# A change to a kernel

A Trainium2 kernel in raw Bass. Each change is traced through the code before it is run; then its result is given, and at the end why.

## The inputs

From the reference program:

~~~python
kernel_name = 'mk_gps_d1_gnn_r8_88e38e'
~~~

The reference program's inputs, by name, type and shape:

~~~text
x: float32 [6250, 256]
src: int32 [200000]
dst: int32 [200000]
L0_gnn_W1: float32 [256, 128]
L0_gnn_b1: float32 [128]
L0_gnn_W2: float32 [128, 1]
L0_gnn_b2: float32 [1]
L0_mix_kln_weight: float32 [8, 1, 32]
L0_mix_kln_bias: float32 [8, 1, 32]
L0_mix_vln_weight: float32 [8, 1, 32]
L0_mix_vln_bias: float32 [8, 1, 32]
L0_ffn_router_w1: float32 [256, 128]
L0_ffn_router_b1: float32 [128]
L0_ffn_router_w2: float32 [128, 6]
L0_ffn_router_b2: float32 [6]
L0_ffn_expert_w1: float32 [6, 256, 256]
L0_ffn_expert_b1: float32 [6, 256]
L0_ffn_expert_w2: float32 [6, 256, 256]
L0_ffn_expert_b2: float32 [6, 256]
L0_ffn_expert_w3: float32 [6, 256, 256]
L0_ffn_expert_b3: float32 [6, 256]
~~~

## The kernel

This version passes the check below. Parts that the changes do not touch are left out, as marked.

~~~python
from contextlib import ExitStack
import numpy as np
import concourse.bass as bass
from concourse import mybir
ALU = mybir.AluOpType
ACT = mybir.ActivationFunctionType
AX = mybir.AxisListType
F32 = mybir.dt.float32
I32 = mybir.dt.int32
U32 = mybir.dt.uint32
P = 128
NODES, DIM = 6250, 256
EDGES = 200000
HID = 128
HEADS = 8
HEAD_DIM = DIM // HEADS
EXPERTS = 6
HALVES = DIM // P
LN_EPS = 1e-5
HEAD_EPS = 1e-5
BLOCKS = -(-NODES // P)
LAST_ROWS = NODES - (BLOCKS - 1) * P
ROW = DIM + 1
LEVELS = 18
COLS = -(-EDGES // P**2) * P
HALF = 2**LEVELS // P // 2
TAIL = COLS - HALF
TURNED = 7
LAG = 2
STATS_AFTER = ((2, 0), (3, 0))
FRONT_FIRST = (1, 6)
FRONT_AT = {(8, 6): (6, 7), (9, 6): (7, 9), (10, 6): (9, 10), (11, 10): (10, 11), (11, 6): (11, 13), (12, 11): (13, 14),
            (12, 6): (14, 15), (13, 12): (15, 16), (13, 6): (16, 18), (14, 13): (18, 19), (14, 6): (19, 20), (15, 14): (20, 22)}
FRONT_END = ((15, 6), (16, 15), (16, 6))
GATED_AT = {(17, 16): (0, 24), (17, 6): (24, 49)}
MIX_AT = {(18, 17): (0, 5), (18, 6): (5, 8)}
MIX_AFTER = {2: 8, 8: 9, 14: 10, 20: 11, 26: 12}
MIX_FIRST = 8
MIX_TILES = 4
MIX_BATCHES = -(-BLOCKS // MIX_TILES)
Y_SLOTS = 4
LOAD_ROWS = 125
LOAD_COLS = EDGES // LOAD_ROWS
DST_BITS = 13
DST_MASK = 2**DST_BITS - 1
BLOCK_SHIFT = DST_BITS + 7
KEY_BASE = 0x38000000
PAD_KEY = float(np.array([KEY_BASE | (BLOCKS * P) << DST_BITS], np.int32).view(np.float32)[0])
CHUNKS = -(-EDGES // P)
TILES = COLS // P
GROUP = 16
GROUPS_PER_BLOCK = 2
STEPS_PER_BLOCK = GROUP * GROUPS_PER_BLOCK
STEPS = STEPS_PER_BLOCK * BLOCKS
assert STEPS >= CHUNKS
SHARED = 2
SHARED_AT = BLOCKS + 1
CUT_ROUNDS = -(-(CHUNKS + BLOCKS - 1) // STEPS_PER_BLOCK)
CUT_STEPS = CUT_ROUNDS * STEPS_PER_BLOCK
assert COLS >= CUT_STEPS + STEPS_PER_BLOCK and COLS >= STEPS + STEPS_PER_BLOCK
PLACES = 8
SUM_BANKS = 4
assert STEPS_PER_BLOCK % SUM_BANKS == 0
BANK = 512
PICKS = 3
RUNS = ((0, 4), (4, 8), (8, 12), (12, GROUP))
NORM_PIECES = 10
def pieces(first, second, third, **others):
    places = dict(first=first, second=second, third=third, add=[at + 1 for at in third], **others)
    assert first[-1] < places["move"] and places["begin"] < min(places["add"][0], places["norm"] + 4)
    assert max(places["add"][-1], places["share"] + 1) <= places["spread"] < STEPS_PER_BLOCK
    return places
BESIDE = pieces([5 * e for e in range(EXPERTS)], [5 * e + 2 for e in range(EXPERTS)], [5 * e + 4 for e in range(EXPERTS)],
                gates=1, bias=2, begin=3, norm=6, root=12, turn=18, router=20, logits=22, peak=24, probs=26, top=27, index=28,
                share=29, move=30, spread=31)
ALONE = pieces([0, 1, 4, 8, 12, 16], [2, 5, 9, 13, 17, 20], [6, 10, 14, 18, 21, 23],
               gates=0, bias=1, begin=2, norm=0, root=7, turn=10, router=12, logits=14, peak=16, probs=18, top=19, index=20,
               share=21, move=17, spread=24)
def splits(level):
    return level not in (TURNED, LEVELS - 1, LEVELS)
def exchanges_before(level, bit):
    return level * (level - 1) // 2 + level - 1 - bit
def has_lone(bit, half):
    return distance(bit) >= P and bit >= TURNED and half == (bit < LEVELS - 1)
def stored_pairs(bit, half):
    if half == 0:
        return 0, HALF
    return HALF, COLS if bit < TURNED or distance(bit) < P else HALF + TAIL // (2 * P) * 2 * P
def instructions(level, bit, half):
    if bit == LEVELS - 1:
        return 2 if half == 0 else 1
    both_signs = bit == level - 1 and splits(level) and not (half == 1 and 4 * distance(bit) > TAIL and bit >= TURNED)
    return (4 if both_signs else 2) + has_lone(bit, half)
def instructions_before(level, bit, half):
    return sum(instructions(k, b, half) for k in range(1, level + 1) for b in range(k) if k < level or b > bit)
def turns_before(level, bit):
    if level <= TURNED:
        return 0
    return 2 * (level - TURNED - 1) + (2 if bit < TURNED else 1)
def is_after_turn(level, bit):
    return level > TURNED and bit in (level - 1, TURNED - 1)
def distance(bit):
    return 2**bit if bit < TURNED else 2 ** (bit - TURNED)
assert HALF // 2 < TAIL < HALF // 2 + 2 * P
def gps_layer(nc, a, out, y_table, kept_keys):
    with ExitStack() as ctx:
        def sb(name, shape, dt=F32):
            return ctx.enter_context(nc.sbuf_tensor(name, shape, dt))
        def sem(name):
            return ctx.enter_context(nc.semaphore(name))
# ... lines 111 to 122 left out
        N_FIELDS = 6
# ... lines 124 to 141 left out
        gathered = gath_mem[:, 0:GROUP * ROW].rearrange("p (s n) -> p s n", s=GROUP)
        onehot = sort_mem[:, :].rearrange("p (s n) -> p s n", s=STEPS_PER_BLOCK)
        used = [0]
        def early(n):
            at = used[0]
            used[0] += n
            assert used[0] <= (SHARED_AT + SHARED) * ROW
            return acc_mem[:, at:at + n]
        def slots(t, n=2):
            return t.rearrange("p (s n) -> p s n", s=n)
# ... lines 152 to 165 left out
        def after(n):
            at = late[0]
            late[0] += n
            assert late[0] <= HALVES * BLOCKS * P
            return feat_mem[:, at:at + n]
# ... lines 171 to 193 left out
        step_idx = sb("step_idx", [P, STEPS_PER_BLOCK], U32)
        front_at = [2 * COLS]
        def in_front(n):
            at = front_at[0]
            front_at[0] += n
            assert front_at[0] <= GROUP * ROW
            return gath_mem[:, at:at + n]
# ... lines 201 to 209 left out
        exp_sum, top, top_i, top_f, top_w = after(2), after(8), after(8).bitcast(U32), after(2), after(4)
        gate_1, gate_2, gates = (after(EXPERTS) for _ in range(3))
        probs = sb("probs", [P, 8])
        counts = after(8)[0:BLOCKS, :]
        turned = ctx.enter_context(nc.psum_tensor("turned", [P, 4 * BANK], F32))
        front = ctx.enter_context(nc.psum_tensor("front", [P, 4 * BANK], F32))
        def bank(i):
            return front[:, i * BANK:(i + 1) * BANK]
# ... lines 218 to 251 left out
        S = {name: sem(name) for name in names}
# ... lines 253 to 257 left out
        rows_in = [sem(f"rows_in{i}") for i in range(GROUP)]
        N_CONSTS = 16
        SPREAD_LINKS = 3
        N_SMALL = 13
        N_MIX_LOADS = 6
        FULL = BLOCKS - 1
        PAIRS = FULL // 2
        TABLE_PARTS = ((0, P), (P, HALF), (HALF, COLS))
        X_PARTS = ((0, 21), (21, BLOCKS))
        N_NORM, N_ROUTE = 8, 10
        FFN_LINKS = N_NORM + N_ROUTE
        def sides(t, bit, half):
            if bit == LEVELS - 1:
                return t[:, 0:TAIL].unsqueeze(1), t[:, HALF:COLS].unsqueeze(1)
            if bit == LEVELS - 2 and half == 1:
                return t[:, HALF:HALF + TAIL - HALF // 2].unsqueeze(1), t[:, HALF + HALF // 2:COLS].unsqueeze(1)
            at, to = stored_pairs(bit, half)
            pairs = t[:, at:to].rearrange("p (g t d) -> p g t d", t=2, d=distance(bit))
            return pairs[:, :, 0, :], pairs[:, :, 1, :]
        def lone(t, bit):
            if bit == LEVELS - 1:
                return t[:, TAIL:HALF]
            if bit == LEVELS - 2:
                return t[:, HALF + TAIL - HALF // 2:HALF + HALF // 2]
            return t[:, stored_pairs(bit, 1)[1]:COLS]
        ordered = keys[exchanges_before(LEVELS + 1, LEVELS) % 2]
# ... lines 284 to 286 left out
        def _(sp):
# ... lines 288 to 292 left out
            sp.wait_ge(S["x_zeroed"], 1)
            sp.dma_start(base[0:LAST_ROWS, FULL, :], a["x"][FULL * P:NODES, :]).then_inc(x_loaded[1], 16)
            sp.dma_start(gnn_w1[:, :, :], a["L0_gnn_W1"].rearrange("(h p) n -> p h n", p=P)).then_inc(S["small_loaded"], 16)
            sp.dma_start(gnn_b1[:, :], a["L0_gnn_b1"].rearrange("(p o) -> p o", o=1)).then_inc(S["small_loaded"], 16)
# ... lines 297 to 303 left out
            with nc.allow_non_contiguous_dma(reason="biases and head weights with the feature on the partition, once"):
                for bias, name in ((b1, "L0_ffn_expert_b1"), (b2, "L0_ffn_expert_b2")):
                    for h in range(HALVES):
                        sp.dma_start(bias[:, :, h], a[name][:, h * P:(h + 1) * P].rearrange("e p -> p e")).then_inc(S["small_loaded"], 16)
                for t, name in ((k_col_w, "kln_weight"), (k_col_b, "kln_bias")):
                    for h in range(HALVES):
# ... lines 310 to 314 left out
            with sp.Fori(0, FULL // Y_SLOTS) as i:
                for s in range(Y_SLOTS):
                    sp.wait_ge(S["y_ready"], Y_SLOTS * i + s + 1)
                    sp.dma_start(y_table[bass.ds((Y_SLOTS * i + s) * P, P), :], y_out[:, s, :]).then_inc(y_stored[s], 16)
            sp.wait_ge(S["y_ready"], BLOCKS)
            sp.dma_start(y_table[FULL * P:BLOCKS * P, :], y_out[:, 0, :]).then_inc(y_stored[0], 16)
            for half in range(2):
                sp.wait_ge(sorted_half[half], instructions_before(LEVELS, -1, half))
# ... lines 323 to 327 left out
            def store_all(first):
                with sp.Fori(0, FULL) as b:
                    sp.wait_ge(S["ey_added"], 1 + EXPERTS * (first + b + 1))
                    sp.dma_start(out[bass.ds(b * P, P), :], y_acc).then_inc(S["row_stored"], 16)
                sp.wait_ge(S["ey_added"], 1 + EXPERTS * (first + BLOCKS))
                sp.dma_start(out[FULL * P:NODES, :], y_acc[0:LAST_ROWS, :]).then_inc(S["row_stored"], 16)
                sp.wait_ge(S["row_stored"], 1 + 16 * (first + BLOCKS))
            store_all(0)
            sp.wait_ge(S["flag_ready"], 1)
            sp.wait_ge(S["kept_stored"], 16)
            with sp.If(sp.value_load(late_flag[:, :], min_val=0, max_val=1)):
                sp.wait_ge(S["onehot_ready"], STEPS + GROUP)
                sp.wait_ge(S["sum_ps"], STEPS + STEPS_PER_BLOCK)
                sp.dma_start(ordered, kept_keys).then_inc(S["kept_loaded"], 16)
                store_all(BLOCKS)
        @block.gpsimd
        def _(pool):
            nc.gpsimd.memset(base[:, FULL, :], 0.0).then_inc(S["x_zeroed"], 1)
            nc.gpsimd.iota(row_no[:, :], pattern=[[0, 1]], base=0, channel_multiplier=1).then_inc(S["consts"], 1)
            nc.gpsimd.iota(bound[:, :], pattern=[[1, BLOCKS + 1]], base=0, channel_multiplier=0).then_inc(S["consts"], 1)
# ... lines 348 to 353 left out
            nc.gpsimd.memset(ones[:, :], 1.0).then_inc(S["consts"], 1)
            nc.gpsimd.memset(probs[:, :], -1.0).then_inc(S["consts"], 1)
            nc.gpsimd.memset(minus_half[:, :], -0.5).then_inc(S["consts"], 1)
            nc.gpsimd.memset(minus_one[:, :], -1.0).then_inc(S["consts"], 1)
# ... lines 358 to 382 left out
            nc.gpsimd.tensor_tensor(centre[:, :], centre[:, :], ident[:, :], ALU.add).then_inc(S["consts"], 1)
            pool.nop().then_inc(S["zed_ready"], 1)
            for part, (at, to) in enumerate(X_PARTS):
                mean, variance, scale, shift = x_mean_var[:, at:to, 0], x_mean_var[:, at:to, 1], x_rstd[:, at:to], x_bias[:, at:to]
# ... lines 387 to 440 left out
            pool.wait_ge(S["pool_step"], n + 7 + 3 * HALVES)
            nc.gpsimd.tensor_tensor(kv_a, kv_a, same_head[:, :].unsqueeze(1).broadcast_to([P, HALVES, P]),
                                    ALU.mult).then_inc(S["pool_step"], 1)
            pool.wait_ge(S["pool_step"], n + 8 + 3 * HALVES)
            nc.gpsimd.tensor_scalar(kv_a, kv_a, 1.0 / NODES, None, ALU.mult).then_inc(S["pool_step"], 1)
            pool.wait_ge(S["pool_step"], n + 9 + 3 * HALVES)
            nc.gpsimd.tensor_tensor(kv[:, :, :], kv_a, ident[:, :].unsqueeze(1).broadcast_to([P, HALVES, P]),
                                    ALU.add).then_inc(S["kv_final"], 1)
            pool.wait_ge(S["kv_final"], 1)
            for s in range(Y_SLOTS):
                pool.wait_ge(y_stored[s], 16 * (FULL // Y_SLOTS + (s == 0)))
            nc.gpsimd.memset(acc_mem[:, :], 0.0).then_inc(S["acc_zeroed"], 1)
            def gather_round(i, staged_before):
                for g in range(GROUPS_PER_BLOCK):
                    pool.wait_ge(S["idx_staged"], GROUPS_PER_BLOCK * i + g + 1 + staged_before)
                    for start, end in RUNS:
                        pool.wait_ge(S["sum_ps"], STEPS_PER_BLOCK * i + g * GROUP + end + STEPS_PER_BLOCK - GROUP)
                        pool.nop().then_inc(S["slot_free"], 1)
                        for slot in range(start, end):
                            j = g * GROUP + slot
                            nc.gpsimd.indirect_dma_start(
                                out=gathered[:, slot, :], out_offset=None, in_=y_table,
                                in_offset=bass.IndirectOffsetOnAxis(ap=step_idx[:, j:j + 1], axis=0)).then_inc(rows_in[slot], 16)
            with nc.gpsimd.Fori(0, BLOCKS) as i:
                gather_round(i, 0)
            pool.wait_ge(S["flag_ready"], 1)
            with nc.gpsimd.If(pool.value_load(late_flag[:, :], min_val=0, max_val=1)):
                pool.wait_ge(S["sum_added"], SUM_BANKS + STEPS)
                pool.wait_ge(S["kept_loaded"], 16)
                nc.gpsimd.iota(step_no, pattern=[[1, CUT_STEPS]], base=0, channel_multiplier=0,
                               allow_small_or_imprecise_dtypes=True).then_inc(S["cut_consts"], 1)
                nc.gpsimd.memset(neg_block, -float(P)).then_inc(S["cut_consts"], 1)
                nc.gpsimd.memset(acc_w, float(ROW)).then_inc(S["cut_consts"], 1)
                pool.wait_ge(S["counts_ps"], 1)
                nc.gpsimd.memset(acc_mem[:, :], 0.0).then_inc(S["acc_zeroed"], 1)
                with nc.gpsimd.Fori(0, CUT_ROUNDS) as i:
                    gather_round(i + BLOCKS, 1)
        @block.scalar
        def _(act):
            act.nop().then_inc(S["h1_ready"], HALVES)
            act.nop().then_inc(S["h2_ready"], HALVES)
            act.wait_ge(S["small_loaded"], 16 * N_SMALL)
            act.wait_ge(x_loaded[0], 16)
            act.wait_ge(S["x_norm"], 1)
            def norm(u, tiles):
                act.wait_ge(S["xT_ps"], u)
                for s in range(tiles):
                    act.wait_ge(S["x_norm"], 1)
                    nc.scalar.activation(xs[:, s, :], base[:, 2 * u + s, :], ACT.Identity, bias=x_bias[:, bass.ds(2 * u + s, 1)],
                                         scale=x_rstd[:, bass.ds(2 * u + s, 1)]).then_inc(S["xs_ready"], 1)
            def keep_turned(u, tiles):
                act.wait_ge(S["xT_ps"], u + 1)
                act.wait_ge(S["dev_ps"], u)
                act.wait_ge(S["xT_filed"], u)
                nc.scalar.activation(xsT[:, :, 0:tiles * P], ps_xT[:, :, 0:tiles * P], ACT.Copy).then_inc(S["xT_ready"], 1)
            def file_turned(u, tiles):
                act.wait_ge(S["xT_ready"], u + 1)
                act.wait_ge(S["x_norm"], 1)
                nc.scalar.activation(xnT[:, :, bass.ds(2 * P * u, tiles * P)], xsT[:, :, 0:tiles * P], ACT.Copy).then_inc(S["xT_filed"], 1)
            def front_round(u):
                tiles, next_tiles, far_tiles = (2 if not isinstance(u, int) or u + k < PAIRS else 1 for k in range(3))
# ... lines 502 to 504 left out
                act.wait_ge(S["hid_ps"], u + 1)
                nc.scalar.activation(hid[:, 0:tiles * P], ps_hid[:, 0:tiles * P], ACT.Relu, bias=gnn_b1[:, 0:1]).then_inc(S["hid_ready"], 1)
                following = not isinstance(u, int) or u + 1 <= PAIRS
                if following:
# ... lines 509 to 527 left out
            def finish_front():
                act.wait_ge(S["z_summed"], 1 + PAIRS + 1)
                nc.scalar.activation(kv_a, ps_z[:, :, 0:P], ACT.Copy).then_inc(S["z_copied"], 1)
                nc.scalar.activation(z_sum, ps_z[:, :, P], ACT.Copy).then_inc(S["z_copied"], 1)
                nc.scalar.activation(gate, ps_logit, ACT.Sigmoid, bias=gnn_b2[:, 0:1]).then_inc(S["gate_ready"], 1)
                act.wait_ge(S["z_row_ps"], HALVES)
                nc.scalar.activation(z_row, ps_z_row, ACT.Copy).then_inc(S["z_row_ready"], 1)
            def gated(t):
                s = t % Y_SLOTS
                act.wait_ge(S["y_params"], 2)
                if t >= Y_SLOTS:
                    act.wait_ge(y_stored[s], 16 * (t // Y_SLOTS))
                nc.scalar.activation(y_out[:, s, 0:DIM], base[:, t, :], ACT.Identity, bias=y_bias[:, t:t + 1], scale=y_scale[:, t:t + 1])
                nc.scalar.activation(y_out[:, s, DIM:ROW], gate[:, t:t + 1], ACT.Copy).then_inc(S["y_ready"], 1)
            def keep_mixed(batch):
                at, to = batch * MIX_TILES, min(batch * MIX_TILES + MIX_TILES, BLOCKS)
                act.wait_ge(S["mix_ps"], batch + 1)
                act.wait_ge(S["y_ready"], to)
                nc.scalar.activation(base[:, at:to, :], ps_mix[batch % 2][:, 0:to - at, :], ACT.Copy).then_inc(S["mix_done"], 1)
            def copy_upper(level, bit):
                into = keys[exchanges_before(level, bit) % 2]
                for half in range(2):
                    act.wait_ge(half_turned[half], turns_before(level, bit))
                    if bit == LEVELS - 1 and half == 0:
                        act.nop().then_inc(upper_copied[0], 1)
                    else:
                        nc.scalar.activation(sides(into, bit, half)[1], sides(turned, bit, half)[1], ACT.Copy).then_inc(upper_copied[half], 1)
# ... lines 555 to 568 left out
            def keep_rel(part):
                at, to = TABLE_PARTS[part]
                act.wait_ge(S["fields_ready"], 2 * part + 2)
                nc.scalar.activation(step_rel[:, at:to], step_rel[:, at:to].bitcast(I32), ACT.Copy).then_inc(S["rel_ready"], 1)
            def stage(i, t, g):
                at = slice(g * GROUP, (g + 1) * GROUP)
                act.wait_ge(S["sum_ps"], STEPS_PER_BLOCK * i + GROUP * (g + 1))
                nc.scalar.activation(step_idx[:, at], step_dst[:, bass.ds(STEPS_PER_BLOCK * t + GROUP * g, GROUP)],
                                     ACT.Copy).then_inc(S["idx_staged"], 1)
            def relu(m, slot, ps_done, ps, sb_t, bias, ready):
                act.wait_ge(ps_done, m + 1)
                for h in range(HALVES):
                    nc.scalar.activation(sb_t[:, slot % 2, h, :], ps[:, h, :], ACT.Relu, bias=bias[:, slot, h:h + 1]).then_inc(ready, 1)
            def act_round(i, t, n, steps, experts, lead, mixing=False):
                places = BESIDE if steps else ALONE
                for j in range(STEPS_PER_BLOCK):
# ... lines 585 to 599 left out
                    if lead and j == places["root"]:
                        act.wait_ge(S["x2_var"], n + 2)
                        nc.scalar.activation(rstd[:, 1:2], mean_var[:, 1:2], ACT.Sqrt, bias=ln_eps[:, 0:1]).then_inc(S["x2_std"], 1)
                    if lead and j == places["turn"]:
                        act.wait_ge(S["x2T_ps"], n + 2)
                        nc.scalar.activation(next_T, ps_x2T, ACT.Copy).then_inc(S["x2T_ready"], 1)
                    if lead and j == places["router"]:
                        act.wait_ge(S["router_ps"], n + 2)
                        nc.scalar.activation(router_hid, ps_router, ACT.Relu, bias=router_b1[:, 0:1]).then_inc(S["router_ready"], 1)
                    if lead and j == places["peak"]:
                        act.wait_ge(S["logit_max_ready"], n + 2)
# ... lines 611 to 650 left out
        def _(pe):
            pe.nop().then_inc(S["z_summed"], 1)
            pe.nop().then_inc(S["sum_ps"], STEPS_PER_BLOCK)
            pe.wait_ge(S["consts"], N_CONSTS)
            pe.wait_ge(S["small_loaded"], 16 * N_SMALL)
            pe.wait_ge(S["z_zeroed"], 1)
            def turn_rows(u, tiles):
                pe.wait_ge(S["xs_ready"], 2 * u + tiles)
                pe.wait_ge(S["xT_ready"], u)
                for s in range(tiles):
                    for h in range(HALVES):
                        last = nc.tensor.transpose(ps_xT[:, h, s * P:(s + 1) * P], xs[:, s, h * P:(h + 1) * P], ident[:, :])
                last.then_inc(S["xT_ps"], 1)
            def sum_z(u, tiles):
                pe.wait_ge(S["zed_ready"], 1 + u + 1)
                for s in range(tiles):
                    for h in range(HALVES):
                        part = zed[:, HALVES * s + h, :]
                        last = nc.tensor.matmul(ps_z[:, h, :], part[:, 0:P], part, start=False, stop=False, skip_group_check=True)
                last.then_inc(S["z_summed"], 1)
# ... lines 671 to 705 left out
            def finish_front():
                sum_z(PAIRS, 1)
                pe.wait_ge(S["diag_ready"], HALVES)
                for h in range(HALVES):
                    nc.tensor.matmul(ps_z_row[:, h, :], ones[:, :], diag_sum[:, h, :], start=True, stop=True).then_inc(S["z_row_ps"], 1)
            def mix(batch):
                if batch == 0:
                    pe.wait_ge(S["kv_final"], 1)
                if batch >= 2:
                    pe.wait_ge(S["mix_done"], batch - 1)
                for t in range(batch * MIX_TILES, min(batch * MIX_TILES + MIX_TILES, BLOCKS)):
                    sums = ps_mix[batch % 2][:, t % MIX_TILES, :]
                    nc.tensor.matmul(sums, ident[:, :], base[:, t, :], start=True, stop=False)
                    for h in range(HALVES):
                        last = nc.tensor.matmul(sums[:, h * P:(h + 1) * P], xnT[:, h, t * P:(t + 1) * P], kv[:, h, :],
                                                start=False, stop=(h == 1))
                last.then_inc(S["mix_ps"], 1)
            def turn(level, bit):
                held = keys[exchanges_before(level, bit) % 2]
                for half in range(2):
                    pe.wait_ge(sorted_half[half], instructions_before(level, bit, half))
                    for at in range(half * HALF, COLS if half else HALF, P):
                        last = nc.tensor.transpose(turned[:, at:at + P], held[:, at:at + P], ident[:, :])
                    last.then_inc(half_turned[half], 1)
# ... lines 730 to 741 left out
            for half in range(2):
                pe.wait_ge(sorted_half[half], instructions_before(LEVELS, -1, half))
                for at in range(half * HALF, COLS if half else HALF, P):
                    last = nc.tensor.transpose(turned[:, at:at + P], ordered[:, at:at + P], ident[:, :])
                last.then_inc(S["sorted_turned"], 1)
            pe.wait_ge(S["mix_done"], MIX_FIRST)
            pe.wait_ge(S["place_ready"], 1)
            for c in range(TILES):
                last = nc.tensor.matmul(front[0:1, c * P:c * P + P], place[:, c:c + 1], ident[:, :], start=True, stop=True)
            last.then_inc(S["places_ps"], 1)
            pe.wait_ge(S["fields_ready"], 2 * len(TABLE_PARTS))
            pe.wait_ge(S["marks_ready"], 2)
            nc.tensor.matmul(ps_row_sums, ones[:, :], row_sums, start=True, stop=True).then_inc(S["marks_ps"], 1)
            def step(i, j, marked_before):
                slot, group = j % GROUP, j // GROUP
                for start, end in RUNS:
                    if slot == start:
                        pe.wait_ge(S["onehot_ready"], STEPS_PER_BLOCK * i + group * GROUP + end + marked_before)
                pe.wait_ge(S["sum_added"], STEPS_PER_BLOCK * i + j + 1)
                pe.wait_ge(rows_in[slot], 16 * (GROUPS_PER_BLOCK * i + group + 1))
                nc.tensor.matmul(ps_sum[j % SUM_BANKS], onehot[:, j, :], gathered[:, slot, :], start=True,
                                 stop=True).then_inc(S["sum_ps"], 1)
            def first_layer(n, e):
                m = EXPERTS * n + e
                pe.wait_ge(S["h1_ready"], HALVES * m + HALVES)
                if e == 0:
                    pe.wait_ge(S["this_ready"], n + 1)
                for o in range(HALVES):
                    for h in range(HALVES):
                        last = nc.tensor.matmul(ps_h1[:, o, :], w1[:, e, h, o * P:(o + 1) * P], this_T[:, h, :],
                                                start=(h == 0), stop=(h == 1))
                last.then_inc(S["h1_ps"], 1)
            def second_layer(m, e):
                pe.wait_ge(S["h2_ready"], HALVES * m + HALVES)
                pe.wait_ge(S["h1_ready"], HALVES * m + 2 * HALVES)
                for o in range(HALVES):
                    for h in range(HALVES):
                        last = nc.tensor.matmul(ps_h2[:, o, :], w2[:, e, h, o * P:(o + 1) * P], h1_T[:, e % 2, h, :],
                                                start=(h == 0), stop=(h == 1))
                last.then_inc(S["h2_ps"], 1)
            def third_layer(m, e):
                pe.wait_ge(S["ey_added"], m + 1)
                pe.wait_ge(S["h2_ready"], HALVES * m + 2 * HALVES)
                for h in range(HALVES):
                    last = nc.tensor.matmul(ps_y, h2_T[:, e % 2, h, :], w3[:, e, h, :], start=(h == 0), stop=(h == 1))
                last.then_inc(S["ey_ps"], 1)
            def pe_round(i, n, steps, experts, lead, mixing=False, marked_before=0):
                places = BESIDE if steps else ALONE
                for j in range(STEPS_PER_BLOCK):
                    if steps:
                        step(i, j, marked_before)
                    if mixing and j in MIX_AFTER:
                        mix(MIX_AFTER[j])
                    if experts and j == places["gates"]:
                        pe.wait_ge(S["gates_ready"], n + 1)
                        nc.tensor.transpose(ps_gates_T, gates[:, :], ident[:, :]).then_inc(S["gatesT_ps"], 1)
                    if experts and j == places["bias"]:
                        pe.wait_ge(S["gatesT_ready"], n + 1)
                        nc.tensor.matmul(ps_b3, gates_T, b3[:, :], start=True, stop=True).then_inc(S["b3_ps"], 1)
                    if experts and j in places["first"]:
                        first_layer(n, places["first"].index(j))
                    if experts and j in places["second"]:
                        second_layer(EXPERTS * n + places["second"].index(j), places["second"].index(j))
                    if experts and j in places["third"]:
                        third_layer(EXPERTS * n + places["third"].index(j), places["third"].index(j))
                    if lead and j == places["turn"]:
                        pe.wait_ge(S["x2_norm"], n + 2)
                        pe.wait_ge(S["y_begun"], n + 1)
                        for h in range(HALVES):
                            last = nc.tensor.transpose(ps_x2T[:, h, :], xn2[:, h * P:(h + 1) * P], ident[:, :])
                        last.then_inc(S["x2T_ps"], 1)
                    if lead and j == places["router"]:
                        pe.wait_ge(S["x2T_ready"], n + 2)
                        for h in range(HALVES):
                            last = nc.tensor.matmul(ps_router, router_w1[:, h, :], next_T[:, h, :], start=(h == 0), stop=(h == 1))
                        last.then_inc(S["router_ps"], 1)
                    if lead and j == places["logits"]:
                        pe.wait_ge(S["router_ready"], n + 2)
                        nc.tensor.matmul(ps_l, router_hid, router_w2[:, :], start=True, stop=False)
                        nc.tensor.matmul(ps_l, ones[0:1, :], router_b2[:, :], start=False, stop=True).then_inc(S["logits_ps"], 1)
            pe.wait_ge(S["places_ready"], 1)
            pe.wait_ge(S["flag_step"], 7)
            pe_round(0, -2, True, False, False, mixing=True)
            pe.wait_ge(S["mix_done"], MIX_BATCHES)
            pe_round(1, -1, True, False, True)
            pe.wait_ge(S["weights_loaded"], 16 * 3 * EXPERTS)
            with nc.tensor.Fori(2, BLOCKS) as i:
                pe_round(i, i - 2, True, True, True)
            pe_round(None, BLOCKS - 2, False, True, True)
            pe_round(None, BLOCKS - 1, False, True, False)
            pe.wait_ge(S["flag_ready"], 1)
            with nc.tensor.If(pe.value_load(late_flag[:, :], min_val=0, max_val=1)):
                pe.wait_ge(S["sum_added"], SUM_BANKS + STEPS)
                pe.wait_ge(S["ey_added"], 1 + EXPERTS * BLOCKS)
                pe.wait_ge(S["below_ready"], 4)
                for n, (which, at) in enumerate(((0, 0), (0, 1), (1, 1))):
                    last = nc.tensor.matmul(ps_counts[:, n:n + 1], below[:, which, at:at + BLOCKS], ones[:, 0:1], start=True, stop=True)
                last.then_inc(S["counts_ps"], 1)
                pe.wait_ge(S["counts_ready"], 2)
                nc.tensor.matmul(ps_end, upto[:, :], counts[:, 4:5], start=True, stop=True).then_inc(S["ends_ps"], 1)
                pe.wait_ge(S["past_ready"], 2)
# ... lines 843 to 871 left out
        def _(dve):
            dve.nop().then_inc(S["sum_added"], SUM_BANKS)
            dve.nop().then_inc(S["ey_added"], 1)
            dve.nop().then_inc(S["row_stored"], 1)
            nc.vector.memset(bank(3), 0.0).then_inc(S["z_zeroed"], 1)
            nc.vector.memset(keys[1], PAD_KEY).then_inc(S["key_step"], 1)
# ... lines 878 to 894 left out
            def statistics(part):
                at, to = X_PARTS[part]
                dve.wait_ge(x_loaded[part], 16 * (part + 1))
                dve.wait_ge(S["x_zeroed"], 1)
                per = 7
                with nc.vector.Fori(at // per, to // per) as t:
                    for k in range(per):
                        nc.vector.bn_stats(x_stats[:, per * t + k, :], base[:, per * t + k, :]).then_inc(S["x_stat"], 1)
                dve.wait_ge(S["x_stat"], to)
                for t in range(at, to):
                    nc.vector.bn_aggr(x_mean_var[:, t, :], x_stats[:, t, :]).then_inc(S["x_stats_ready"], 1)
            def exchange(level, bit, half):
# ... lines 907 to 925 left out
                else:
                    runs = lower.shape[1]
                    for r in range(min(runs, len(negated))):
# ... lines 929 to 931 left out
                        for t in range(2):
                            nc.vector.scalar_tensor_tensor(outs[t][:, pick_runs, :], pair[1 - n], -1.0, pair[n], ALU.mult,
                                                           ops[t]).then_inc(sorted_half[t if both else half], 1)
                if has_lone(bit, half):
                    if first and level >= LEVELS - 1:
# ... lines 937 to 950 left out
            def fields(part):
                at, to = TABLE_PARTS[part]
                dve.wait_ge(S["sorted_turned"], 1 if to <= HALF else 2)
                bits = turned[:, at:to].bitcast(I32)
                nc.vector.tensor_scalar(step_dst[:, at:to].bitcast(I32), bits, DST_MASK, None, ALU.bitwise_and).then_inc(S["fields_ready"], 1)
                nc.vector.tensor_scalar(step_rel[:, at:to].bitcast(I32), bits, DST_BITS, P - 1, ALU.logical_shift_right,
                                        ALU.bitwise_and).then_inc(S["fields_ready"], 1)
# ... lines 958 to 998 left out
            def check_chunks():
# ... lines 1000 to 1011 left out
                nc.vector.tensor_reduce(unfit[:, 2 * BLOCKS + 1:2 * BLOCKS + 2], unfit[:, 0:2 * BLOCKS + 1], AX.X, ALU.max).then_inc(S["flag_step"], 1)
                dve.wait_ge(S["flag_step"], 8)
                nc.vector.tensor_scalar(late_flag[:, :], unfit[:, 2 * BLOCKS + 1:2 * BLOCKS + 2], 1.0, None, ALU.min).then_inc(S["flag_ready"], 1)
                dve.wait_ge(S["flag_ready"], 1)
            def mark(first, step, at, count):
                dve.wait_ge(S["sum_ps"], first + count)
                nc.vector.tensor_tensor(onehot[:, at:at + count, :], lane[:, :].unsqueeze(1).broadcast_to([P, count, P]),
                                        step_rel[:, bass.ds(step, count)].unsqueeze(2).broadcast_to([P, count, P]),
                                        ALU.is_equal).then_inc(S["onehot_ready"], count)
            place_regs = [dve.alloc_register(f"place{slot}") for slot in range(PLACES)]
            def load_places(t, j):
                dve.load(place_regs, step_acc[0:1, bass.ds(STEPS_PER_BLOCK * t + j, PLACES)])
            def add_sums(i, j):
                at = STEPS_PER_BLOCK * i + j
                to = dve.snap(place_regs[j % PLACES], min_val=0, max_val=(SHARED_AT + SHARED - 1) * ROW)
                sums = acc_mem[:, bass.ds(to, ROW)]
                dve.wait_ge(S["sum_added"], at + SUM_BANKS)
                dve.wait_ge(S["sum_ps"], at + 1 + STEPS_PER_BLOCK)
                nc.vector.tensor_tensor(sums, sums, ps_sum[j % SUM_BANKS], ALU.add).then_inc(S["sum_added"], 1)
            def shared_sums(b):
                return acc_mem[:, bass.ds(SHARED_AT * ROW + ROW * (b & (SHARED - 1)), ROW)]
            def normalise(n, b, steps, piece):
                links = FFN_LINKS * n + piece + 1
                own = acc_mem[:, bass.ds(ROW * b, ROW)]
                if piece == 0:
                    dve.wait_ge(S["sum_added"], SUM_BANKS + steps)
                    nc.vector.scalar_tensor_tensor(own, shared_sums(b + 1), is_later[:, bass.ds(b, 1)], own, ALU.mult, ALU.add).then_inc(S["ffn_step"], 1)
                    dve.wait_ge(S["ffn_step"], links)
                    dve.nop().then_inc(S["ffn_pass"], 1)
                if piece == 1:
                    dve.wait_ge(S["sum_added"], SUM_BANKS + steps)
                    dve.nop().then_inc(S["ffn_pass"], 1)
                    nc.vector.tensor_copy(shared_sums(b + 1), is_later[:, 0:1].broadcast_to([P, ROW])).then_inc(S["ffn_step"], 1)
                    nc.vector.scalar_tensor_tensor(own, shared_sums(b), is_earlier[:, bass.ds(b, 1)], own, ALU.mult, ALU.add).then_inc(S["ffn_step"], 1)
                    dve.wait_ge(S["ffn_step"], links + 1)
                    dve.nop().then_inc(S["ffn_pass"], 1)
                if piece == 2:
                    dve.wait_ge(S["sum_added"], SUM_BANKS + steps)
                    nc.vector.tensor_scalar(den[:, 0:1], acc_mem[:, bass.ds(ROW * b + DIM, 1)], 1e-12, None, ALU.max).then_inc(S["ffn_step"], 1)
                    dve.wait_ge(S["ffn_step"], links + 1)
                    dve.nop().then_inc(S["ffn_pass"], 1)
                if piece == 3:
                    nc.vector.reciprocal(den[:, 1:2], den[:, 0:1]).then_inc(S["ffn_step"], 1)
                if piece == 4:
                    dve.wait_ge(S["ffn_step"], links)
                    dve.wait_ge(S["sum_added"], SUM_BANKS + steps)
                    nc.vector.scalar_tensor_tensor(x2, acc_mem[:, bass.ds(ROW * b, DIM)], den[:, 1:2], base[:, b, :], ALU.mult,
                                                   ALU.add).then_inc(S["ffn_step"], 1)
                    dve.wait_ge(S["ffn_step"], links + 1)
                    dve.nop().then_inc(S["ffn_pass"], 1)
                if piece == 5:
                    nc.vector.bn_stats(stats[:, :], x2).then_inc(S["ffn_step"], 1)
                if piece == 6:
                    dve.wait_ge(S["ffn_step"], links)
                    dve.nop().then_inc(S["ffn_pass"], 1)
                    nc.vector.bn_aggr(mean_var[:, :], stats[:, :]).then_inc(S["x2_var"], 1)
                if piece == 8:
# ... lines 1069 to 1073 left out
            def route(n, j, places):
# ... lines 1075 to 1078 left out
                if j == places["probs"]:
                    dve.wait_ge(S["exp_ready"], n + 1)
                    nc.vector.reciprocal(exp_sum[:, 1:2], exp_sum[:, 0:1]).then_inc(S["ffn_step"], 1)
                    dve.wait_ge(S["ffn_step"], links + 1)
                    nc.vector.tensor_scalar(probs[:, 0:EXPERTS], exp_l[:, :], exp_sum[:, 1:2], None, ALU.mult).then_inc(S["ffn_step"], 1)
                if j == places["top"]:
                    dve.wait_ge(S["ffn_step"], links + 2)
                    dve.nop().then_inc(S["ffn_pass"], 1)
                    nc.vector.max(top[:, :], probs[:, :]).then_inc(S["ffn_step"], 1)
                    dve.wait_ge(S["ffn_step"], links + 3)
                    nc.vector.tensor_tensor(top_w[:, 0:1], top[:, 1:2], top[:, 0:1], ALU.subtract).then_inc(S["top_diff_ready"], 1)
                    nc.vector.max_index(top_i[:, :], top[:, :], probs[:, :]).then_inc(S["ffn_step"], 1)
                if j == places["index"]:
                    dve.wait_ge(S["ffn_step"], links + 4)
# ... lines 1093 to 1097 left out
                    nc.vector.reciprocal(top_w[:, 3:4], top_w[:, 2:3]).then_inc(S["ffn_step"], 1)
                if j == places["share"] + 1:
                    dve.wait_ge(S["ffn_step"], links + 7)
                    nc.vector.tensor_tensor(top_w[:, 0:1], top_w[:, 1:2], top_w[:, 3:4], ALU.mult).then_inc(S["ffn_step"], 1)
                if j == places["spread"]:
                    dve.wait_ge(S["ffn_step"], links + 8)
                    nc.vector.tensor_scalar(gate_1[:, :], lane[:, 0:EXPERTS], top_f[:, 0:1], top_w[:, 3:4], ALU.is_equal,
                                            ALU.mult).then_inc(S["ffn_step"], 1)
                    nc.vector.tensor_scalar(gate_2[:, :], lane[:, 0:EXPERTS], top_f[:, 1:2], top_w[:, 0:1], ALU.is_equal,
                                            ALU.mult).then_inc(S["ffn_step"], 1)
                    dve.wait_ge(S["ffn_step"], links + N_ROUTE)
                    nc.vector.tensor_tensor(gates[:, :], gate_1[:, :], gate_2[:, :], ALU.add).then_inc(S["gates_ready"], 1)
            def dve_round(i, t, n, block_at, steps, experts, lead, all_steps=STEPS):
                places = BESIDE if steps else ALONE
                for j in range(STEPS_PER_BLOCK):
                    if steps:
                        for start, end in RUNS:
                            if j % GROUP == start + 1:
                                ahead = j - 1 + GROUP
                                mark(STEPS_PER_BLOCK * i + ahead, STEPS_PER_BLOCK * t + ahead, ahead % STEPS_PER_BLOCK, end - start)
                        if j % PLACES == 0:
                            load_places(t, j)
                        add_sums(i, j)
                    if experts and j == places["begin"]:
                        dve.wait_ge(S["row_stored"], 1 + 16 * n)
                        dve.wait_ge(S["b3_ps"], n + 1)
                        nc.vector.tensor_tensor(y_acc, x2, ps_b3, ALU.add).then_inc(S["y_begun"], 1)
                        dve.wait_ge(S["y_begun"], n + 1)
                    if experts and j in places["add"]:
                        e = places["add"].index(j)
                        m = EXPERTS * n + e
                        dve.wait_ge(S["ey_added"], m + 1)
                        dve.wait_ge(S["ey_ps"], m + 1)
                        nc.vector.scalar_tensor_tensor(y_acc, ps_y, gates[:, e:e + 1], y_acc, ALU.mult, ALU.add).then_inc(S["ey_added"], 1)
                    if lead and places["norm"] <= j < places["norm"] + NORM_PIECES:
                        normalise(n + 1, block_at, STEPS_PER_BLOCK * i + j + 1 if steps else all_steps, j - places["norm"])
                    if lead:
                        route(n + 1, j, places)
            dve.wait_ge(S["rel_ready"], 1)
            dve.wait_ge(S["kept_stored"], 16)
            dve.wait_ge(S["marks_ready"], 2)
            mark(0, 0, 0, GROUP)
            check_chunks()
            dve.wait_ge(S["rel_ready"], len(TABLE_PARTS))
            dve.wait_ge(S["places_ready"], 1)
            dve.wait_ge(S["acc_zeroed"], 1)
            dve_round(0, 0, -2, None, True, False, False)
            dve.wait_ge(S["mix_done"], MIX_BATCHES)
            dve_round(1, 1, -1, 0, True, False, True)
            with nc.vector.Fori(2, BLOCKS) as i:
                dve_round(i, i, i - 2, i - 1, True, True, True)
            dve_round(None, None, BLOCKS - 2, FULL, False, True, True)
            dve_round(None, None, BLOCKS - 1, None, False, True, False)
            with nc.vector.If(dve.value_load(late_flag[:, :], min_val=0, max_val=1)):
                dve.wait_ge(S["kept_loaded"], 16)
                dve.wait_ge(S["sum_ps"], STEPS + STEPS_PER_BLOCK)
                bits = ordered[:, 0:COLS].bitcast(I32)
                nc.vector.tensor_scalar(dst_of_edge.bitcast(I32), bits, DST_MASK, None, ALU.bitwise_and).then_inc(S["cut_fields_ready"], 1)
                nc.vector.tensor_scalar(src_of_edge.bitcast(I32), bits, DST_BITS, DST_MASK, ALU.logical_shift_right,
                                        ALU.bitwise_and).then_inc(S["cut_fields_ready"], 1)
                ends = ordered.rearrange("p (c n) -> p c n", n=P)
                limits = bound[:, :].bitcast(F32).unsqueeze(2).broadcast_to([P, BLOCKS + 1, TILES])
                for n, lane_of in enumerate((P - 1, 0)):
                    keys_at = ends[:, :, lane_of].unsqueeze(1).broadcast_to([P, BLOCKS + 1, TILES])
# ... lines 1162 to 1205 left out
INPUTS = ["x", "src", "dst", "L0_gnn_W1", "L0_gnn_b1", "L0_gnn_W2", "L0_gnn_b2", "L0_mix_kln_weight", "L0_mix_kln_bias",
          "L0_mix_vln_weight", "L0_mix_vln_bias", "L0_ffn_router_w1", "L0_ffn_router_b1", "L0_ffn_router_w2", "L0_ffn_router_b2",
          "L0_ffn_expert_w1", "L0_ffn_expert_b1", "L0_ffn_expert_w2", "L0_ffn_expert_b2", "L0_ffn_expert_w3", "L0_ffn_expert_b3"]
def kernel(**inputs):
# ... lines 1210 to 1213 left out
    for name in INPUTS:
        arrays[f"in_{name}"] = np.ascontiguousarray(inputs[name])
        shape, dt = arrays[f"in_{name}"].shape, mybir.dt.from_np(arrays[f"in_{name}"].dtype)
        aps[name] = nc.dram_tensor(f"in_{name}", shape, dt, kind="ExternalInput").ap()
    out = nc.dram_tensor("out_rows", (NODES, DIM), F32, kind="ExternalOutput").ap()
    y_table = nc.dram_tensor("gated_rows", (BLOCKS * P, ROW), F32, kind="Internal").ap()
    kept_keys = nc.dram_tensor("kept_keys", (P, COLS), F32, kind="Internal").ap()
# ... lines 1221 to 1224 left out
~~~

## The check

Each version is built for the chip and then run in the instruction-level simulator with its race detector on. The run must end, and the outputs must be finite and agree with the reference within bounds. A version can fail by a data race, a semaphore race, a deadlock, NaN or inf, wrong values, a read of memory that it has not written, or a refusal by the build. The simulator fills memory that was never written with NaN and refuses most reads of bytes that still belong to an earlier tile.

## Change 1, to the kernel above

~~~diff
--- before.py
+++ after.py
@@ -52,7 +52,8 @@
 GROUPS_PER_BLOCK = 2
 STEPS_PER_BLOCK = GROUP * GROUPS_PER_BLOCK
 STEPS = STEPS_PER_BLOCK * BLOCKS
-assert STEPS >= CHUNKS
+LAST_STEPS = STEPS_PER_BLOCK - (STEPS - CHUNKS)
+assert 0 < LAST_STEPS <= STEPS_PER_BLOCK
 SHARED = 2
 SHARED_AT = BLOCKS + 1
 CUT_ROUNDS = -(-(CHUNKS + BLOCKS - 1) // STEPS_PER_BLOCK)
@@ -74,7 +75,7 @@
                 gates=1, bias=2, begin=3, norm=6, root=12, turn=18, router=20, logits=22, peak=24, probs=26, top=27, index=28,
                 share=29, move=30, spread=31)
 ALONE = pieces([0, 1, 4, 8, 12, 16], [2, 5, 9, 13, 17, 20], [6, 10, 14, 18, 21, 23],
-               gates=0, bias=1, begin=2, norm=0, root=7, turn=10, router=12, logits=14, peak=16, probs=18, top=19, index=20,
+               gates=2, bias=3, begin=5, norm=2, root=9, turn=12, router=14, logits=15, peak=16, probs=18, top=19, index=20,
                share=21, move=17, spread=24)
 def splits(level):
     return level not in (TURNED, LEVELS - 1, LEVELS)
@@ -450,7 +451,7 @@
             for s in range(Y_SLOTS):
                 pool.wait_ge(y_stored[s], 16 * (FULL // Y_SLOTS + (s == 0)))
             nc.gpsimd.memset(acc_mem[:, :], 0.0).then_inc(S["acc_zeroed"], 1)
-            def gather_round(i, staged_before):
+            def gather_round(i, staged_before, steps=STEPS_PER_BLOCK):
                 for g in range(GROUPS_PER_BLOCK):
                     pool.wait_ge(S["idx_staged"], GROUPS_PER_BLOCK * i + g + 1 + staged_before)
                     for start, end in RUNS:
@@ -458,11 +459,13 @@
                         pool.nop().then_inc(S["slot_free"], 1)
                         for slot in range(start, end):
                             j = g * GROUP + slot
-                            nc.gpsimd.indirect_dma_start(
-                                out=gathered[:, slot, :], out_offset=None, in_=y_table,
-                                in_offset=bass.IndirectOffsetOnAxis(ap=step_idx[:, j:j + 1], axis=0)).then_inc(rows_in[slot], 16)
-            with nc.gpsimd.Fori(0, BLOCKS) as i:
+                            if j < steps:
+                                nc.gpsimd.indirect_dma_start(
+                                    out=gathered[:, slot, :], out_offset=None, in_=y_table,
+                                    in_offset=bass.IndirectOffsetOnAxis(ap=step_idx[:, j:j + 1], axis=0)).then_inc(rows_in[slot], 16)
+            with nc.gpsimd.Fori(0, FULL) as i:
                 gather_round(i, 0)
+            gather_round(FULL, 0, LAST_STEPS)
             pool.wait_ge(S["flag_ready"], 1)
             with nc.gpsimd.If(pool.value_load(late_flag[:, :], min_val=0, max_val=1)):
                 pool.wait_ge(S["sum_added"], SUM_BANKS + STEPS)
@@ -752,13 +755,17 @@
             pe.wait_ge(S["fields_ready"], 2 * len(TABLE_PARTS))
             pe.wait_ge(S["marks_ready"], 2)
             nc.tensor.matmul(ps_row_sums, ones[:, :], row_sums, start=True, stop=True).then_inc(S["marks_ps"], 1)
-            def step(i, j, marked_before):
+            def step(i, j, marked_before, steps):
+                if j >= steps:
+                    pe.nop().then_inc(S["sum_ps"], 1)
+                    return
                 slot, group = j % GROUP, j // GROUP
                 for start, end in RUNS:
                     if slot == start:
                         pe.wait_ge(S["onehot_ready"], STEPS_PER_BLOCK * i + group * GROUP + end + marked_before)
                 pe.wait_ge(S["sum_added"], STEPS_PER_BLOCK * i + j + 1)
-                pe.wait_ge(rows_in[slot], 16 * (GROUPS_PER_BLOCK * i + group + 1))
+                missing = sum(k % GROUP == slot for k in range(LAST_STEPS, STEPS_PER_BLOCK)) if marked_before else 0
+                pe.wait_ge(rows_in[slot], 16 * (GROUPS_PER_BLOCK * i + group + 1 - missing))
                 nc.tensor.matmul(ps_sum[j % SUM_BANKS], onehot[:, j, :], gathered[:, slot, :], start=True,
                                  stop=True).then_inc(S["sum_ps"], 1)
             def first_layer(n, e):
@@ -785,11 +792,11 @@
                 for h in range(HALVES):
                     last = nc.tensor.matmul(ps_y, h2_T[:, e % 2, h, :], w3[:, e, h, :], start=(h == 0), stop=(h == 1))
                 last.then_inc(S["ey_ps"], 1)
-            def pe_round(i, n, steps, experts, lead, mixing=False, marked_before=0):
+            def pe_round(i, n, steps, experts, lead, mixing=False, marked_before=0, here=STEPS_PER_BLOCK):
                 places = BESIDE if steps else ALONE
                 for j in range(STEPS_PER_BLOCK):
                     if steps:
-                        step(i, j, marked_before)
+                        step(i, j, marked_before, here)
                     if mixing and j in MIX_AFTER:
                         mix(MIX_AFTER[j])
                     if experts and j == places["gates"]:
@@ -825,8 +832,9 @@
             pe.wait_ge(S["mix_done"], MIX_BATCHES)
             pe_round(1, -1, True, False, True)
             pe.wait_ge(S["weights_loaded"], 16 * 3 * EXPERTS)
-            with nc.tensor.Fori(2, BLOCKS) as i:
+            with nc.tensor.Fori(2, FULL) as i:
                 pe_round(i, i - 2, True, True, True)
+            pe_round(FULL, FULL - 2, True, True, True, here=LAST_STEPS)
             pe_round(None, BLOCKS - 2, False, True, True)
             pe_round(None, BLOCKS - 1, False, True, False)
             pe.wait_ge(S["flag_ready"], 1)
@@ -1021,7 +1029,10 @@
             place_regs = [dve.alloc_register(f"place{slot}") for slot in range(PLACES)]
             def load_places(t, j):
                 dve.load(place_regs, step_acc[0:1, bass.ds(STEPS_PER_BLOCK * t + j, PLACES)])
-            def add_sums(i, j):
+            def add_sums(i, j, steps):
+                if j >= steps:
+                    dve.nop().then_inc(S["sum_added"], 1)
+                    return
                 at = STEPS_PER_BLOCK * i + j
                 to = dve.snap(place_regs[j % PLACES], min_val=0, max_val=(SHARED_AT + SHARED - 1) * ROW)
                 sums = acc_mem[:, bass.ds(to, ROW)]
@@ -1107,7 +1118,7 @@
                                             ALU.mult).then_inc(S["ffn_step"], 1)
                     dve.wait_ge(S["ffn_step"], links + N_ROUTE)
                     nc.vector.tensor_tensor(gates[:, :], gate_1[:, :], gate_2[:, :], ALU.add).then_inc(S["gates_ready"], 1)
-            def dve_round(i, t, n, block_at, steps, experts, lead, all_steps=STEPS):
+            def dve_round(i, t, n, block_at, steps, experts, lead, all_steps=STEPS, here=STEPS_PER_BLOCK):
                 places = BESIDE if steps else ALONE
                 for j in range(STEPS_PER_BLOCK):
                     if steps:
@@ -1117,7 +1128,7 @@
                                 mark(STEPS_PER_BLOCK * i + ahead, STEPS_PER_BLOCK * t + ahead, ahead % STEPS_PER_BLOCK, end - start)
                         if j % PLACES == 0:
                             load_places(t, j)
-                        add_sums(i, j)
+                        add_sums(i, j, here)
                     if experts and j == places["begin"]:
                         dve.wait_ge(S["row_stored"], 1 + 16 * n)
                         dve.wait_ge(S["b3_ps"], n + 1)
@@ -1144,8 +1155,9 @@
             dve_round(0, 0, -2, None, True, False, False)
             dve.wait_ge(S["mix_done"], MIX_BATCHES)
             dve_round(1, 1, -1, 0, True, False, True)
-            with nc.vector.Fori(2, BLOCKS) as i:
+            with nc.vector.Fori(2, FULL) as i:
                 dve_round(i, i, i - 2, i - 1, True, True, True)
+            dve_round(FULL, FULL, FULL - 2, FULL - 1, True, True, True, here=LAST_STEPS)
             dve_round(None, None, BLOCKS - 2, FULL, False, True, True)
             dve_round(None, None, BLOCKS - 1, None, False, True, False)
             with nc.vector.If(dve.value_load(late_flag[:, :], min_val=0, max_val=1)):
~~~

### Trace

1. The hunks in order:
 - Constants: `LAST_STEPS = STEPS_PER_BLOCK - (STEPS - CHUNKS)` plus an assert.
 - `ALONE`: gates, bias, begin, norm, root, turn, router and logits move later.
 - `gather_round`: gathers are issued only for `j < steps`. Round 48 is peeled; it touches `gathered` and `rows_in[slot]`.
 - PE `step`: for `j >= steps`, `pe.nop().then_inc(S["sum_ps"], 1)` and return. `missing` lowers the `rows_in` wait.
 - `pe_round`: new `here`; the last round is peeled.
 - `add_sums`: for `j >= steps`, `dve.nop().then_inc(S["sum_added"], 1)` and return.
 - `dve_round`: the same `here` and the same peel.

2. Numbers. BLOCKS = 49, CHUNKS = 1563, STEPS = 1568, FULL = 48, so LAST_STEPS = 32 - 5 = 27. Chunk 1562 holds the last 64 edges and is j = 1562 - 1536 = 26, which is kept. Steps j = 27..31 are chunks 1563..1567, wholly `PAD_KEY`. The pad block is number 49, past the 49 output blocks 0..48, so these steps carry no real edge. The assert 0 < 27 <= 32 holds.

3. `ALONE` asserts: first[-1] = 16 < move 17. begin 5 < min(add[0] = 7, norm + 4 = 6). max(24, 22) <= 24 < 32. All hold. Does norm piece 4 overwrite `x2` before begin reads it? Begin is at j = 5 and piece 4 at j = 6, with `dve.wait_ge(S["y_begun"], n + 1)` between. Piece 6 is at j = 8 and root at 9; norm ends at j = 11 and turn is 12; router 14 precedes logits 15. PE's transpose at 12 still waits `x2_norm` and `y_begun`. The orders that are printed survive; parts of `act_round`, `route` and `normalise` are left out.

4. Gather, round 48. For g = 0 all 16 slots are issued; for g = 1 slots 0..10 are (j = 16..26). Slots 11..15 get one increment of 16 fewer. PE at j = 26, slot 10, waits `rows_in[10]` for 16 * (96 + 1 + 1) = 1568, and slot 10 received 98 gathers. For j >= 27 PE no longer waits. In the cut rounds, slots 11..15 subtract `missing` = 1 when `marked_before` is nonzero. The call passing it is in lines 843 to 871, left out. The main path is consistent.

5. Index ranges with a Python int. `mark` in round 48 has its last trip at j = 29: ahead = 44, count 4, columns 1580..1583, below COLS = 1664. It waits `sum_ps` for 1584, that is 32 initial plus 1552 steps, reached by step 1551 (j = 15). It needs none of the nops. Gather's last wait is also 1536 + 16 + 16 + 16 = 1584.

6. Totals. `sum_ps` still receives 32 per round, and `sum_added` too. The last block's normalisation waits `SUM_BANKS + STEPS` = 1572, the total over all adds and nops, so it cannot be met until add 26 has finished. A missing count is therefore not a hang.

7. Is the PE nop ordered with the matmuls before it? In round 48 PE issues, at j = 26, `nc.tensor.matmul(ps_sum[j % SUM_BANKS], ...).then_inc(S["sum_ps"], 1)`. No PE place falls at j = 26 (first 25, second 27, third 24, logits 22). The next PE instruction is `pe.nop().then_inc(S["sum_ps"], 1)` for j = 27. The Trainium skill's PSUM page states that a nop is a sequencer instruction, and that its increment can fire while an earlier matmul is in flight, since the sequencer waits only for dispatch. An increment on the engine instruction means completion.

8. Which PE waits bound what is in flight? Step 26 waits `sum_added` for 1536 + 26 + 1 = 1563 = 4 + 1559, so adds through step 1558 (j = 22) are done. Matmuls j = 23..26 may be unfinished by that wait. `first_layer` at j = 25 adds waits on `h1_ready` for earlier work only. Matmul 26 has nothing after it before nop 27.

9. Does some wait close it for later nops? After nop 27, `second_layer` for e = 5 waits for the ReLU of `first_layer` issued at j = 25. That proves matmul 25 complete, not 26. Nop 28 and nop 29 follow. `third_layer` at j = 29 runs after nop 29 and waits for `h2_ready` of the second layer issued after matmul 26. Only nops 30 and 31 are ordered behind matmul 26.

10. Who waits on those values? `add_sums(48, 26)` has at = 1562 and waits `sum_ps` for at + 1 + 32 = 1595. Matmul 26 is meant to bring it to 1595. With matmul 25 done, the count is 1594; nop 27 can make it 1595 with matmul 26 still writing `ps_sum[2]`. DVE's other guard is `sum_added` >= 1562 + 4 = 1566, which covers add 25 only. So the wait can be met by the wrong increment, and the DVE tensor_tensor would then read a bank that PE is writing. No other DVE wait proves matmul 26 finished: at j = 25 and 26 they concern ffn and routing work, apart from `mark`'s wait on `sum_ps` for 1580 at j = 25.

11. Do the old nops have the same exposure? The initial `pe.nop()` with 32 precedes every matmul. `act.nop()` in `copy_upper` follows a wait on `half_turned`. The pool nop on `slot_free` increments a semaphore of its own after a wait. The new nop instead shares a semaphore with in-flight matmuls of its own engine, so the earlier uses do not cover it.

12. The DVE nop on `sum_added`. Add 26 is followed at j = 26 by the probs piece: a reciprocal, then `dve.wait_ge(S["ffn_step"], links + 1)`. DVE is strict FIFO, so that wait stands after add 26, and nop 27 comes later. This one looks closed, if the reciprocal's completion implies add 26's.

13. Weighing. Values, counts, ranges and asserts hold. The fault is the pair matmul 26 / nop 27 (and nops 28 and 29) on `sum_ps` against the wait for 1595. It lies on the main path, in the single peeled round 48. The semaphore condition comes before its consequence, a PSUM read against a matmul write, so a race on the semaphore is the expected first report, with the data race second. What could still let it pass is a simulator that retires a PE nop in order behind matmuls.

Verdict before the run: it fails with a semaphore race (chance of passing: 16 in 100).

### Result

The version failed with a semaphore race.

~~~text
SemaphoreRace: PE (I-4189) increments semaphore 169:sum_ps from 1595 to 1596 and is not ordered after DVE (I-9495)'s wait for it >= 1592, which can be met by PE (I-4169) (incremented it to 1592) and also by this update: on hardware the wait may pass after either.
~~~

## Trying a fix

Steps 7, 8 and 10 found this: I-4189, 1595 to 1596, is nop 27. The 1592 in the message is `add_sums`'s wait for j = 23, met by matmul 23. The nop must follow add 26's completion; the nop on `sum_added` gets the same order.

~~~diff
--- before.py
+++ after.py
@@ -758,4 +758,5 @@
             def step(i, j, marked_before, steps):
                 if j >= steps:
+                    pe.wait_ge(S["sum_added"], STEPS_PER_BLOCK * i + steps + SUM_BANKS)
                     pe.nop().then_inc(S["sum_ps"], 1)
                     return
@@ -1032,4 +1033,5 @@
             def add_sums(i, j, steps):
                 if j >= steps:
+                    dve.wait_ge(S["sum_added"], STEPS_PER_BLOCK * i + steps + SUM_BANKS)
                     dve.nop().then_inc(S["sum_added"], 1)
                     return
~~~

Both waits ask for 1536 + 27 + 4 = 1567, reached when add 26 completes. Add 26 itself waited for matmul 26, so every nop follows all real sums and the waits that consumed them. The totals stay 1600 and 1572. DVE reaches add 26 using only PE work up to j = 26, so no cycle of waits appears. The shifted `ALONE` places, partly used in lines left out, remain the main risk of a hidden second fault. Chance of passing: 80 in 100.

The patched version passed the check.

The run confirms that the race is gone and no second fault shows; the patched version was not run on a chip. "The nop must follow add 26's completion" is too strong: completion of matmul 26 suffices. So PE's wait cures with more order than needed and gives up overlap of add 26 with PE's work at j = 27. The DVE wait's need was not tested alone. "using only PE work up to j = 26" guessed at left-out lines.

## Why change 1 failed

The deciding rule is on the Trainium skill's PSUM page: a nop's increment waits for the dispatch of earlier instructions, not for their completion. Before the change every step's increment of `sum_ps` in round 48 was attached to its matmul, and matmuls complete in program order, so a count stood for finished sums. On a chip the nop could let DVE read a `ps_sum` bank before or while PE writes it.

The trace in hindsight. Step 7 decided it, naming the nop at j = 27 that shares `sum_ps` with unfinished matmuls. Step 6 is false as worded where it ends that a missing count is not a hang: the wait for 1572 needs every count, so a missing one would hang. There is no hang because the nops supply the counts. Step 8 already held the reported case, matmuls 23 to 26 unfinished behind the wait for 1563, but steps 10 and 13 followed only the wait for 1595. The order from `second_layer` that step 9 uses is issued after nop 27, so it does not protect add 23.

The result settles the doubt in step 13 about a simulator that retires PE nops in order. Step 12's closure of the DVE nop stays open: it is conditional, `links` in `route` is on a left-out line, and the patched version adds a wait there without testing the nop alone. Step 4 left the caller that passes `marked_before` unseen.

To carry over. When a skipped engine step is replaced by a nop that keeps the semaphore count, check every consumer wait that does not count the nop, not only the last. The nop must be ordered after that wait, or after the increments that the wait counts have landed; either order is enough.
